# Placement of the first pair's softmax exponentials in the ScalarE prologue of a hand-synchronised LoRA FFN kernel

A Trainium2 kernel in raw Bass, reviewed for correctness before it was run.

## The reference

~~~python
import numpy as np
import jax
import jax.numpy as jnp
def _softmax(x, axis=-1):
    return jax.nn.softmax(x, axis=axis)
def _gelu(x):
    return jax.nn.gelu(x, approximate=True)
def _silu(x):
    return jax.nn.silu(x)
def _sigmoid(x):
    return jax.nn.sigmoid(x)
def _layernorm(x, axis=-1, eps=1e-05):
    m = jnp.mean(x, axis=axis, keepdims=True)
    v = jnp.var(x, axis=axis, keepdims=True)
    return (x - m) / jnp.sqrt(v + eps)
def _scatter_add(tgt, idx, src, axis=0):
    return tgt.at[idx].add(src)
def _segment_sum(src, seg, n):
    return jax.ops.segment_sum(src, seg, n)
kernel_name = 'mk_adaln_ffn_d1_seqx_r2_6c5863'
def setup_inputs(seed: int=0):
    np.random.seed(seed)
    _w = jnp.asarray
    def _rec_inputs():
        import jax
        import jax.numpy as jnp
        _rk = jax.random.key(seed)
        x = -0.000125 + 0.9999 * jax.random.normal(jax.random.fold_in(_rk, 1), (8, 512, 2048), jnp.float32)
        _lenS = 512 - jax.random.randint(jax.random.fold_in(_rk, 7), (8,), 0, max(1, 512 // 4) + 1, jnp.int32)
        _lenS2 = 512 - jax.random.randint(jax.random.fold_in(_rk, 8), (8,), 0, max(1, 512 // 4) + 1, jnp.int32)
        itok_B_3_7 = jax.random.randint(jax.random.fold_in(_rk, 11), (8,), 3, 8, jnp.int32)
        return (x, itok_B_3_7)
    x, itok_B_3_7 = _rec_inputs()
    def _L0_cond_setup():
        import jax, jax.numpy as jnp
        import numpy as np
        RANK = 16
        ALPHA = 16.0
        SCALING = ALPHA / RANK
        N_ADAPTERS = 8
        IN_F = 2048
        OUT_F = 2048
        BATCH = 4
        SEQ = 1024
        key = jax.random.key(seed)
        kx, ka, kb, ki = jax.random.split(key, 4)
        x = jax.random.normal(kx, (BATCH, SEQ, IN_F), dtype=jnp.float32)
        A = jax.random.normal(ka, (N_ADAPTERS, OUT_F, RANK), dtype=jnp.float32) * 0.02
        B = jax.random.normal(kb, (N_ADAPTERS, RANK, IN_F), dtype=jnp.float32) * 0.02
        adapter_ids = jax.random.randint(ki, (BATCH,), 0, N_ADAPTERS, dtype=jnp.int32)
        return {'x': x, 'A': A, 'B': B, 'adapter_ids': adapter_ids}
    _L0_cond_all = _L0_cond_setup()
    _L0_cond_in = {k: v for k, v in _L0_cond_all.items() if k in ('A', 'B')}
    del _L0_cond_all
    def _L0_ffn_setup():
        import jax, jax.numpy as jnp
        import numpy as np
        import math
        B, S, IN, OUT = (4, 1024, 2048, 2048)
        E, R, K = (8, 64, 128)
        SCALE = 64.0 / 64.0
        MULTIPLIER = 1.0
        key = jax.random.key(seed)
        ks = jax.random.split(key, 6)
        return {'x': jax.random.normal(ks[0], (B, S, IN), jnp.float32), 'W_org': jax.random.normal(ks[1], (OUT, IN), jnp.float32) * 0.02, 'lora_down': jax.random.normal(ks[2], (E, IN, R), jnp.float32) * 0.02, 'lora_up': jax.random.normal(ks[3], (E, R, OUT), jnp.float32) * 0.02, 'lora_keys': jax.random.normal(ks[4], (E, K), jnp.float32), 'Wq': jax.random.normal(ks[5], (K, IN), jnp.float32) * 0.02}
    _L0_ffn_all = _L0_ffn_setup()
    _L0_ffn_in = {k: v for k, v in _L0_ffn_all.items() if k in ('W_org', 'lora_down', 'lora_up', 'lora_keys', 'Wq')}
    del _L0_ffn_all
    return {'x': x, 'itok_B_3_7': itok_B_3_7, 'L0_cond_A': _L0_cond_in['A'], 'L0_cond_B': _L0_cond_in['B'], 'L0_ffn_W_org': _L0_ffn_in['W_org'], 'L0_ffn_lora_down': _L0_ffn_in['lora_down'], 'L0_ffn_lora_up': _L0_ffn_in['lora_up'], 'L0_ffn_lora_keys': _L0_ffn_in['lora_keys'], 'L0_ffn_Wq': _L0_ffn_in['Wq']}
def reference(x, itok_B_3_7, L0_cond_A, L0_cond_B, L0_ffn_W_org, L0_ffn_lora_down, L0_ffn_lora_up, L0_ffn_lora_keys, L0_ffn_Wq):
    import jax
    import jax.numpy as jnp
    def _L0_cond_ref(x, A, B, adapter_ids):
        import jax, jax.numpy as jnp
        import numpy as np
        RANK = 16
        ALPHA = 16.0
        SCALING = ALPHA / RANK
        N_ADAPTERS = 8
        IN_F = 2048
        OUT_F = 2048
        BATCH = 4
        SEQ = 1024
        B_sel = B[adapter_ids]
        A_sel = A[adapter_ids]
        Bx = jnp.einsum('bni,bri->bnr', x, B_sel)
        out = jnp.einsum('bnr,bor->bno', Bx, A_sel)
        return out * SCALING
    def _L0_ffn_ref(x, W_org, lora_down, lora_up, lora_keys, Wq):
        import jax, jax.numpy as jnp
        import numpy as np
        import math
        B, S, IN, OUT = (4, 1024, 2048, 2048)
        E, R, K = (8, 64, 128)
        SCALE = 64.0 / 64.0
        MULTIPLIER = 1.0
        base = jnp.einsum('bsi,oi->bso', x, W_org)
        q = jnp.einsum('bi,ki->bk', x.mean(axis=1), Wq)
        scores = jnp.einsum('bk,ek->be', q, lora_keys) / math.sqrt(K)
        coeffs = jax.nn.softmax(scores, axis=-1)
        h = jnp.einsum('bsi,eir->bser', x, lora_down)
        delta = jnp.einsum('be,bser,ero->bso', coeffs, h, lora_up)
        return base + delta * (SCALE * MULTIPLIER)
    x = x + _L0_ffn_ref(_L0_cond_ref(x, L0_cond_A, L0_cond_B, itok_B_3_7), L0_ffn_W_org, L0_ffn_lora_down, L0_ffn_lora_up, L0_ffn_lora_keys, L0_ffn_Wq)
    return x
_drawn_inputs = setup_inputs
def setup_inputs(seed=0):
    import zlib
    import numpy as np
    out = dict(_drawn_inputs(seed))
    spreads = {}
    factors = {'L0_ffn_lora_down': 8.0, 'L0_ffn_lora_up': 8.0, 'L0_ffn_lora_keys': 8.0, 'L0_ffn_Wq': 8.0}
    for name, (base, spread) in spreads.items():
        noise = np.random.default_rng([zlib.crc32(name.encode()), seed]).standard_normal(out[name].shape)
        drawn = base * np.exp(spread * noise) if base else spread * noise
        out[name] = jnp.asarray(drawn.astype(out[name].dtype))
    for name, factor in factors.items():
        out[name] = (out[name] * factor).astype(out[name].dtype)
    return out
~~~

## The kernel before

This version deadlocked:

~~~text
DeadlockException: Deadlock detected!
simulate(): machine quiescent with 55 timeline(s) still parked — deadlock:
  core 0 I-1490: parked on SemWait { wait: SyncWait { sync_type: semaphore, id: 142, ant_name: Some("halves_used"), wait_mode: sem_ge_imm, wait_value: Some(27), wait_reg: None }, receive_overhead_ns: 8 }
  core 0 I-1492: parked on DeviceAcquire { device: Engine { engine: Activation, component: WAIT_STAGE }, role: OTHER, parts: DeviceParts { mask: 65535, mode: 0 } }
  core 0 I-1494: parked on DeviceAcquire { device: Engine { engine: Activation, component: WAIT_STAGE }, role: OTHER, parts: DeviceParts { mask: 65535, mode: 0 } }
  core 0 I-1496: parked on DeviceAcquire { device: Engine { engine: Activation, component: WAIT_STAGE }, role: OTHER, parts: DeviceParts { mask: 65535, mode: 0 } }
  core 0 I-2103: parked on SemWait { wait: SyncWait { sync_type: semaphore, id: 166, ant_name: Some("exp_done"), wait_mode: sem_ge_imm, wait_value: Some(1), wait_reg: None }, receive_overhead_ns: 7 }
  core 0 I-2105: parked on DeviceAcquire { device: Engine { engine: DVE, component: WAIT_STAGE }, role: OTHER, parts: DeviceParts { mask: 65535, mode: 0 } }
  core 0 I-2107: parked on DeviceAcquire { device: Engine { engine: DVE, component: WAIT_STAGE }, role: OTHER, parts: DeviceParts { mask: 65535, mode: 0 } }
  core 0 I-2109: parked on DeviceAcquire { device: Engine { engine: DVE, component: WAIT_STAGE }, role: OTHER, parts: DeviceParts { mask: 65535, mode: 0 } }
[cut]
~~~

~~~python
import concourse.bass as bass
from concourse import mybir
from contextlib import ExitStack
F32 = mybir.dt.float32
F32R = mybir.dt.float32r
BF16 = mybir.dt.bfloat16
ALU = mybir.AluOpType
ACT = mybir.ActivationFunctionType
AX = mybir.AxisListType
P = 128
PRODUCTS = ((0, 0), (0, 1), (1, 0), (0, 2), (2, 0), (1, 1), (1, 2), (2, 1))
def lora_ffn(nc, x, ids, a_tab, b_tab, w_cat, up, keys_t, ident, sel_x, sel_m, y):
    NB, _, _, S = x.shape
    C = x.shape[2]
    R = a_tab.shape[3]
    O = up.shape[2]
    ER = w_cat.shape[2] - O - P
    KE = ER // P
    E = keys_t.shape[1]
    K = keys_t.shape[0]
    NA = a_tab.shape[0]
    PAIRS = NB // 2
    OJ = O // S
    CW = w_cat.shape[2]
    WCH = 2
    WP = C // WCH
    WRING = 3
    XP = 4
    XC = C // XP
    LAST = PAIRS - 1
    SPLIT = [c for c in range(C) if c % XC != 1]
    NS = len(SPLIT)
    SCORE_SCALE = 1.0 / (S * float(K) ** 0.5)
    NPROD = len(PRODUCTS)
    assert NPROD * R == P and 2 * R * OJ == P and E // 2 == KE
    ctx = ExitStack()
    with ctx:
        def sb(name, shape, dt):
            return ctx.enter_context(nc.sbuf_tensor(name, shape, dt))
        def pb(name, shape, dt=F32):
            return ctx.enter_context(nc.psum_tensor(name, shape, dt))
        def sem(name):
            return ctx.enter_context(nc.semaphore(name))
        xs = sb("xs", [P, 4 * C * S], F32)
        xv = xs[:, :].rearrange("p (s c t) -> p s c t", s=4, c=C)
        up_sb = sb("up_sb", [P, KE, O], F32)
        pw = sb("pw", [P, PAIRS, S], F32)
        gt = sb("gt", [P, KE, NB * R], F32)
        b_raw = [sb(f"b_raw{i}", [P, C * R], F32) for i in range(2)]
        b_split = [sb(f"b_split{i}", [P, C // 2, 2, 2, R], F32R) for i in range(2)]
        x_high = [sb(f"x_high{n}", [P, S], F32R) for n in range(2)]
        x_low = [sb(f"x_low{n}", [P, S], F32R) for n in range(2)]
        scratch = sb("scratch", [P, C * P], F32)
        a_ord = scratch[:, :].rearrange("p (c m) -> p c m", c=C)
        m_slots = [scratch[:, i * C * P // 2:(i + 1) * C * P // 2].bitcast(BF16) for i in range(2)]
        x_part = [sb(f"x_part{i}", [3 * 32, S], BF16) for i in range(2)]
        x_f = sb("x_f", [64, S], F32)
        x_full, x_rest = x_f[0:R, :], x_f[32:32 + R, :]
        x_slots = [sb(f"x_slots{i}", [P, S], BF16) for i in range(2)]
        m_rest = sb("m_rest", [P, S], F32)
        m_part = [sb(f"m_part{k}", [P, S], BF16) for k in range(3)]
        g_scaled = sb("g_scaled", [P, KE, 2, R], F32)
        selx_sb = sb("selx_sb", [3 * 32, P], BF16)
        selm_sb = sb("selm_sb", [P, 3, 2, P], BF16)
        ident_sb = m_part[0][:, :].bitcast(F32)[:, 0:P]
        wat_sb = m_part[1][:, :].bitcast(F32)[:, 0:NB * R]
        keys_sb = sb("keys_sb", [P, E], F32)
        ka = sb("ka", [R, NB, E], F32)
        ones = sb("ones", [R, P], F32)
        x_sum = [sb(f"x_sum{i}", [R, 1], F32) for i in range(2)]
        sum_wide = [sb(f"sum_wide{i}", [R, P], F32) for i in range(2)]
        smax = sb("smax", [P, 2], F32)
        sdif = sb("sdif", [P, 2, E], F32)
        sexp = sb("sexp", [P, 2, E], F32)
        ssum = sb("ssum", [P, 2], F32)
        srec = sb("srec", [P, 2], F32)
        coef = sdif
        a_raw = xs[:, C * S:C * S + NB * C * R].rearrange("p (b c r) -> p b c r", b=NB, c=C)
        w_ring = xs[:, 2 * C * S:2 * C * S + WRING * WCH * CW].rearrange(
            "p (n c m) -> p n c m", n=WRING, c=WCH)
        bx_ps = [pb(f"bx_ps{i}", [P, S]) for i in range(2)]
        m_ps = pb("m_ps", [P, S])
        sel_ps = [pb(f"sel_ps{i}", [P, S]) for i in range(2)]
        y_ps = [pb(f"y_ps{i}", [P, S]) for i in range(3)]
        NY = len(y_ps)
        p_ps = [y_ps[0], y_ps[1], y_ps[2], sel_ps[0]]
        g_ps, wat_ps = sel_ps[1], m_ps
        const_in = sem("const_in")
        a_in = sem("a_in")
        b_in = [sem(f"b_in{i}") for i in range(2)]
        up_in = sem("up_in")
        w_in = [sem(f"w_in{i}") for i in range(WRING)]
        x_in = [[sem(f"x_in{i}_{k}") for k in range(XP)] for i in range(2)]
        stored = [[sem(f"stored{i}_{k}") for k in range(XP)] for i in range(2)]
        ones_set = sem("ones_set")
        parts_cleared = sem("parts_cleared")
        a_ordered = sem("a_ordered")
        w_used = sem("w_used")
        g_copied = sem("g_copied")
        wat_copied = sem("wat_copied")
        pw_act = sem("pw_act")
        pw_dve = sem("pw_dve")
        gt_mm = sem("gt_mm")
        ka_mm = sem("ka_mm")
        gt_copied = sem("gt_copied")
        ka_copied = sem("ka_copied")
        b_high_done = [sem(f"b_high_done{i}") for i in range(2)]
        b_ready = [sem(f"b_ready{i}") for i in range(2)]
        high_done = sem("high_done")
        low_done = sem("low_done")
        halves_used = sem("halves_used")
        bx_done = [sem(f"bx_done{i}") for i in range(2)]
        xc_done = [sem(f"xc_done{i}") for i in range(2)]
        xf_done = [sem(f"xf_done{i}") for i in range(2)]
        x1_done = [sem(f"x1_done{i}") for i in range(2)]
        wide_done = [sem(f"wide_done{i}") for i in range(2)]
        xr_done = [sem(f"xr_done{i}") for i in range(2)]
        x2_done = [sem(f"x2_done{i}") for i in range(2)]
        x3_done = [sem(f"x3_done{i}") for i in range(2)]
        xsel_mm = [sem(f"xsel_mm{i}") for i in range(2)]
        x_slots_done = [sem(f"x_slots_done{i}") for i in range(2)]
        scores_mm = sem("scores_mm")
        max_done = sem("max_done")
        dif_done = sem("dif_done")
        exp_done = sem("exp_done")
        sum_done = sem("sum_done")
        rec_done = sem("rec_done")
        coef_done = sem("coef_done")
        g_scaled_done = sem("g_scaled_done")
        delta_mm = sem("delta_mm")
        mf_done = sem("mf_done")
        m1_done = sem("m1_done")
        mr_done = sem("mr_done")
        m2_done = sem("m2_done")
        m3_done = sem("m3_done")
        msel_mm = sem("msel_mm")
        m_slots_done = sem("m_slots_done")
        y_mm = sem("y_mm")
        y_added = sem("y_added")
        block = ctx.enter_context(nc.Block())
        def slot_of(pair, i):
            return (pair % 2) * 2 + i
        def chunks(pair, i, c, n=1):
            return xs[:, bass.ds((slot_of(pair, i) * C + c) * S, n * S)]
        @block.sync
        def _(sp):
            def load_x(pair, i):
                for k in range(XP):
                    sp.dma_start(chunks(pair, i, k * XC, XC),
                                 x_rows(x, pair, i, k)).then_inc(x_in[i][k], 16)
            def x_rows(t, pair, i, k):
                return t[bass.ds(pair * 2 + i, 1), :, k * XC:(k + 1) * XC, :].rearrange(
                    "b p c t -> (b p) (c t)")
            _, adapter = nc.values_load_multi_w_load_instructions(
                ids[0:1, 0:NB], engines=[mybir.EngineType.SP], min_val=0, max_val=NA - 1)
            for b in range(NB):
                sp.dma_start(a_raw[:, b, :, :].rearrange("p c r -> p (c r)"),
                             a_tab[bass.ds(adapter[b], 1), :, :, :].rearrange("a p c r -> (a p) (c r)")
                             ).then_inc(a_in, 16)
            def load_w(n):
                sp.dma_start(w_ring[:, n % WRING, :, :].rearrange("p c m -> p (c m)"),
                             w_cat[:, n * WCH:(n + 1) * WCH, :].rearrange("p c m -> p (c m)")
                             ).then_inc(w_in[n % WRING], 16)
            def load_b(pair, i):
                if pair > 0:
                    sp.wait_ge(bx_done[i], pair)
                b = pair * 2 + i
                sp.dma_start(b_raw[i][:, :],
                             b_tab[bass.ds(adapter[b], 1), :, :, :].rearrange("a p c r -> (a p) (c r)")
                             ).then_inc(b_in[i], 16)
            load_w(0)
            load_b(0, 0)
            load_b(0, 1)
            for dst, src in ((ident_sb, ident), (keys_sb[:, :], keys_t),
                             (selx_sb[:, :], sel_x), (selm_sb[:, :, :, :], sel_m)):
                sp.dma_start(dst, src).then_inc(const_in, 16)
            for n in range(1, WP):
                if n >= WRING:
                    sp.wait_ge(w_used, n - WRING + 1)
                load_w(n)
            load_x(0, 0)
            sp.wait_ge(a_ordered, XP)
            load_x(0, 1)
            sp.dma_start(up_sb[:, :, :], up).then_inc(up_in, 16)
            sp.wait_ge(w_used, WP)
            for i in range(2):
                load_b(1, i)
                for k in range(XP):
                    sp.wait_ge(x_in[i][k], 16)
                load_x(1, i)
            def store(b, k):
                pair, i = b // 2, b % 2
                sp.wait_ge(y_added, b * C + (k + 1) * XC)
                sp.dma_start(x_rows(y, pair, i, k), chunks(pair, i, k * XC, XC)).then_inc(stored[i][k], 16)
            def reload(b, k):
                pair, i = b // 2, b % 2
                if k == 0:
                    load_b(pair, i)
                sp.wait_ge(stored[i][k], (pair - 1) * 16)
                sp.wait_ge(x_in[i][k], pair * 16)
                sp.dma_start(chunks(pair, i, k * XC, XC),
                             x_rows(x, pair, i, k)).then_inc(x_in[i][k], 16)
            for b in range(NB):
                for k in range(XP):
                    if 4 <= b + 3 < NB:
                        reload(b + 3, k)
                    store(b, k)
            for i in range(2):
                for k in range(XP):
                    sp.wait_ge(stored[i][k], 16 * PAIRS)
        @block.tensor
        def _(pe):
            for n in range(WP):
                pe.wait_ge(w_in[n % WRING], 16 * (n // WRING + 1))
                for cc in range(WCH):
                    c = n * WCH + cc
                    if c % XC == 0:
                        pe.wait_ge(a_ordered, c // XC + 1)
                    w = w_ring[:, n % WRING, cc, :]
                    on = dict(start=(c == 0), stop=(c == C - 1))
                    for j in range(OJ):
                        nc.tensor.matmul(p_ps[j][:, :], a_ord[:, c, :], w[:, j * S:(j + 1) * S], **on)
                    nc.tensor.matmul(g_ps[:, :], a_ord[:, c, :], w[:, O:O + ER], **on)
                    last = nc.tensor.matmul(wat_ps[:, 0:NB * R], w[:, O + ER:CW], a_ord[:, c, :], **on)
                last.then_inc(w_used, 1)
            def bx(pair, i, first, end):
                if first == 0:
                    pe.wait_ge(b_ready[i], pair + 1)
                for c in range(first * XC, end * XC):
                    if c in SPLIT:
                        n = SPLIT.index(c)
                        pe.wait_ge(low_done, (pair * 2 + i) * NS + n + 1)
                        b2 = b_split[i][:, :, :, :, :].rearrange("p q h c r -> p (q h c r)")
                        at = (c // 2 * 4 + c % 2) * R
                        for half in (x_high, x_low):
                            mm = nc.tensor.matmul(bx_ps[i][0:48, :], b2[:, at:at + 48], half[n % 2][:, :],
                                                  start=(c == 0 and half is x_high),
                                                  stop=(c == C - 1 and half is x_low))
                        if c < C - 1:
                            mm.then_inc(halves_used, 1)
                    else:
                        pe.wait_ge(x_in[i][c // XC], pair * 16 + 16)
                        mm = nc.tensor.matmul(bx_ps[i][0:R, :], b_raw[i][:, c * R:(c + 1) * R],
                                              chunks(pair, i, c), start=False, stop=False)
                if end == XP:
                    mm.then_inc(bx_done[i], 1)
            bx(0, 0, 0, XP)
            pe.wait_ge(const_in, 16 * 4)
            pe.wait_ge(g_copied, 1)
            for k in range(KE):
                mm = nc.tensor.transpose(g_ps[:, k * P:(k + 1) * P], m_rest[:, k * P:(k + 1) * P],
                                         ident_sb)
            mm.then_inc(gt_mm, 1)
            pe.wait_ge(wat_copied, 1)
            for b in range(NB):
                mm = nc.tensor.matmul(wat_ps[0:R, b * E:(b + 1) * E], wat_sb[:, b * R:(b + 1) * R],
                                      keys_sb[:, :], start=True, stop=True)
            mm.then_inc(ka_mm, 1)
            bx(0, 1, 0, XP)
            pe.wait_ge(pw_act, 2 * PAIRS)
            pe.wait_ge(pw_dve, 2 * PAIRS)
            pe.wait_ge(gt_copied, 1)
            pe.wait_ge(ka_copied, 1)
            pe.wait_ge(up_in, 16)
            def select_x(pair, i):
                pe.wait_ge(x3_done[i], pair + 1)
                nc.tensor.matmul(sel_ps[i][:, :], selx_sb[:, :], x_part[i][:, :],
                                 start=True, stop=True).then_inc(xsel_mm[i], 1)
            def scores(pair):
                for i in range(2):
                    pe.wait_ge(wide_done[i], pair + 1)
                    mm = nc.tensor.matmul(m_ps[:, i * E:(i + 1) * E], sum_wide[i][:, :],
                                          ka[:, bass.ds(pair * 2 + i, 1), :].rearrange("r b e -> r (b e)"),
                                          start=True, stop=True)
                mm.then_inc(scores_mm, 1)
            def delta(pair, first, end):
                if first == 0:
                    pe.wait_ge(g_scaled_done, pair * 2 + 2)
                for k in range(first, end):
                    for j in range(OJ):
                        mm = nc.tensor.matmul(m_ps[2 * R * j:2 * R * (j + 1), :],
                                              g_scaled[:, k, :, :].rearrange("p i r -> p (i r)"),
                                              up_sb[:, k, j * S:(j + 1) * S],
                                              start=(k == 0), stop=(k == KE - 1))
                if end == KE:
                    mm.then_inc(delta_mm, 1)
            def select_m(pair):
                pe.wait_ge(m3_done, pair + 1)
                for i in range(2):
                    for j in range(OJ):
                        n = i * OJ + j
                        if n < 2:
                            pe.wait_ge(x_slots_done[n], pair + 1)
                        else:
                            pe.wait_ge(m_slots_done, pair * 2 * OJ + n - 1)
                        for k in range(3):
                            rows = slice(2 * R * j, 2 * R * (j + 1))
                            mm = nc.tensor.matmul(sel_ps[n % 2][:, :], selm_sb[rows, k, i, :],
                                                  m_part[k][rows, :], start=(k == 0), stop=(k == 2))
                        mm.then_inc(msel_mm, 1)
            def update(pair, n):
                i, c = n // C, n % C
                if c % 4 == 0:
                    pe.wait_ge(m_slots_done, pair * 2 * OJ + i * OJ + c // 4 + 1)
                if n >= NY:
                    pe.wait_ge(y_added, pair * 2 * C + n - NY + 1)
                nc.tensor.matmul(y_ps[n % NY][:, :], m_slots[i][:, c * P:(c + 1) * P],
                                 x_slots[i][:, :], start=True, stop=True).then_inc(y_mm, 1)
            def batch_updates(pair, i, between):
                for k in range(C // 4):
                    for n in range(4):
                        update(pair, i * C + k * 4 + n)
                    between(k)
            def next_bx(pair):
                return lambda k: bx(pair, 1, k - 1, k) if k else None
            def step(pair, more):
                batch_updates(pair, 0, next_bx(pair + 1))
                bx(pair + 1, 1, XP - 1, XP)
                select_x(pair + 1, 0)
                scores(pair + 1)
                batch_updates(pair, 1, lambda k: delta(pair + 1, k - 1, k) if k else None)
                delta(pair + 1, KE - 1, KE)
                select_x(pair + 1, 1)
                if more:
                    bx(pair + 2, 0, 0, XP)
                select_m(pair + 1)
            scores(0)
            bx(1, 0, 0, XP)
            select_x(0, 0)
            delta(0, 0, KE)
            select_x(0, 1)
            select_m(0)
            with pe.Fori(0, PAIRS - 2) as g:
                step(g, True)
            step(PAIRS - 2, False)
            for i in range(2):
                batch_updates(LAST, i, lambda k: None)
        @block.scalar
        def _(act):
            def high_half(pair, i, n):
                c = SPLIT[n]
                if n == 0 or c // XC != SPLIT[n - 1] // XC:
                    act.wait_ge(x_in[i][c // XC], pair * 16 + 16)
                before = (pair * 2 + i) * (NS - 1)
                if n >= 2:
                    act.wait_ge(halves_used, before + n - 1)
                elif i == 1:
                    act.wait_ge(bx_done[0], pair + 1) if n == 1 else act.wait_ge(halves_used, before)
                elif not (isinstance(pair, int) and pair == 0):
                    act.wait_ge(bx_done[1], pair + 0) if n == 1 else act.wait_ge(halves_used, before)
                nc.scalar.copy(x_high[n % 2][:, :], chunks(pair, i, c)).then_inc(high_done, 1)
            def x_parts(pair, i):
                act.wait_ge(bx_done[i], pair + 1)
                if i == 1:
                    act.wait_ge(x3_done[0], pair + 1)
                elif not (isinstance(pair, int) and pair == 0):
                    act.wait_ge(x3_done[1], pair + 0)
                nc.scalar.copy(x_full, bx_ps[i][0:R, :]).then_inc(xc_done[i], 1)
                act.wait_ge(xf_done[i], pair + 1)
                nc.scalar.activation(x_part[i][0:R, :], x_full, ACT.Copy,
                                     accum_out=x_sum[i][:, :]).then_inc(x1_done[i], 1)
                act.wait_ge(x1_done[i], pair + 1)
                nc.scalar.mul(sum_wide[i][:, :], ones[:, :], x_sum[i][:, :]).then_inc(wide_done[i], 1)
                act.wait_ge(xr_done[i], pair + 1)
                nc.scalar.copy(x_part[i][32:32 + R, :], x_rest).then_inc(x2_done[i], 1)
            def x_to_slots(pair, i):
                act.wait_ge(xsel_mm[i], pair + 1)
                nc.scalar.copy(x_slots[i][:, :], sel_ps[i][:, :]).then_inc(x_slots_done[i], 1)
            def exponentials(pair):
                act.wait_ge(dif_done, pair + 1)
                nc.scalar.activation(sexp[:, :, :], sdif[:, :, :], ACT.Exp,
                                     scale=SCORE_SCALE).then_inc(exp_done, 1)
            def m_to_slots(pair):
                for n in range(2 * OJ):
                    act.wait_ge(msel_mm, pair * 2 * OJ + n + 1)
                    nc.scalar.copy(m_slots[n // OJ][:, (n % OJ) * S:(n % OJ + 1) * S],
                                   sel_ps[n % 2][:, :]).then_inc(m_slots_done, 1)
            def all_high(pair, i):
                for n in range(NS):
                    high_half(pair, i, n)
            def m_parts(pair, beside):
                beside(0)
                beside(1)
                act.wait_ge(mf_done, pair + 1)
                nc.scalar.copy(m_part[0][:, :], m_rest[:, :]).then_inc(m1_done, 1)
                beside(2)
                act.wait_ge(mr_done, pair + 1)
                nc.scalar.copy(m_part[1][:, :], m_rest[:, :]).then_inc(m2_done, 1)
                for n in range(3, NS):
                    beside(n)
            def step(pair, more):
                all_high(pair + 1, 1)
                x_parts(pair + 1, 1)
                x_to_slots(pair + 1, 0)
                exponentials(pair + 1)
                x_to_slots(pair + 1, 1)
                m_parts(pair + 1, (lambda n: high_half(pair + 2, 0, n)) if more else (lambda n: None))
                if more:
                    x_parts(pair + 2, 0)
                m_to_slots(pair + 1)
            all_high(0, 0)
            act.wait_ge(ones_set, 1)
            act.wait_ge(parts_cleared, 2)
            x_parts(0, 0)
            for j in range(OJ // 2):
                for g in range(PAIRS):
                    nc.scalar.copy(pw[2 * R * j:2 * R * (j + 1), g, :],
                                   p_ps[j][2 * R * g:2 * R * (g + 1), :]).then_inc(pw_act, 1)
            all_high(0, 1)
            x_parts(0, 1)
            all_high(1, 0)
            x_to_slots(0, 0)
            exponentials(0)
            x_parts(1, 0)
            m_parts(0, lambda n: None)
            x_to_slots(0, 1)
            m_to_slots(0)
            with act.Fori(0, PAIRS - 2) as g:
                step(g, True)
            step(PAIRS - 2, False)
        @block.vector
        def _(dve):
            nc.vector.memset(ones[:, :], 1.0).then_inc(ones_set, 1)
            dve.wait_ge(a_in, 16 * NB)
            for k in range(XP):
                cs = slice(k * XC, (k + 1) * XC)
                nc.vector.tensor_copy(a_ord[:, cs, :].rearrange("p c (b r) -> p c b r", b=NB),
                                      a_raw[:, :, cs, :].rearrange("p b c r -> p c b r")).then_inc(a_ordered, 1)
            def b_halves(pair, i):
                dve.wait_ge(b_in[i], pair * 16 + 16)
                raw = b_raw[i][:, :].rearrange("p (q c r) -> p q c r", c=2, r=R)
                high, low = b_split[i][:, :, 0, :, :], b_split[i][:, :, 1, :, :]
                nc.vector.tensor_copy(high, raw).then_inc(b_high_done[i], 1)
                dve.wait_ge(b_high_done[i], pair + 1)
                nc.vector.tensor_tensor(low, raw, high.bitcast(F32), ALU.subtract).then_inc(b_ready[i], 1)
            def low_half(pair, i, n):
                count = (pair * 2 + i) * NS + n + 1
                dve.wait_ge(high_done, count)
                nc.vector.tensor_tensor(x_low[n % 2][:, :], chunks(pair, i, SPLIT[n]),
                                        x_high[n % 2][:, :].bitcast(F32), ALU.subtract).then_inc(low_done, 1)
            def low_piece(pair, i, k):
                for n in range(NS):
                    if SPLIT[n] // XC == k:
                        low_half(pair, i, n)
            def all_low(pair, i):
                for n in range(NS):
                    low_half(pair, i, n)
            def x_rests(pair, i):
                dve.wait_ge(xc_done[i], pair + 1)
                nc.vector.tensor_tensor(x_full, bx_ps[i][32:32 + R, :], x_full, ALU.add).then_inc(xf_done[i], 1)
                dve.wait_ge(x1_done[i], pair + 1)
                nc.vector.tensor_tensor(x_rest, x_full, x_part[i][0:R, :], ALU.subtract).then_inc(xr_done[i], 1)
                dve.wait_ge(x2_done[i], pair + 1)
                nc.vector.tensor_tensor(x_part[i][64:64 + R, :], x_rest, x_part[i][32:32 + R, :],
                                        ALU.subtract).then_inc(x3_done[i], 1)
            def coefficients(pair):
                dve.wait_ge(scores_mm, pair + 1)
                s = m_ps[:, 0:2 * E].rearrange("p (i e) -> p i e", i=2)
                nc.vector.reduce_max(smax[:, :], s, AX.X).then_inc(max_done, 1)
                dve.wait_ge(max_done, pair + 1)
                nc.vector.tensor_tensor(sdif[:, :, :], s, smax[:, :].unsqueeze(2).broadcast_to([P, 2, E]),
                                        ALU.subtract).then_inc(dif_done, 1)
                dve.wait_ge(exp_done, pair + 1)
                nc.vector.reduce_sum(ssum[:, :], sexp[:, :, :], AX.X).then_inc(sum_done, 1)
                dve.wait_ge(sum_done, pair + 1)
                nc.vector.reciprocal(srec[:, :], ssum[:, :]).then_inc(rec_done, 1)
                dve.wait_ge(rec_done, pair + 1)
                nc.vector.tensor_tensor(coef[:, :, :], sexp[:, :, :], srec[:, :].unsqueeze(2).broadcast_to([P, 2, E]),
                                        ALU.mult).then_inc(coef_done, 1)
                dve.wait_ge(coef_done, pair + 1)
                ce = coef[:, :, :].rearrange("p i (k h) -> p k i h", h=2)
                for h in range(2):
                    rows = slice(h * P // 2, (h + 1) * P // 2)
                    g_in = gt[rows, :, bass.ds(pair * (2 * R), 2 * R)].rearrange("p k (i r) -> p k i r", i=2)
                    nc.vector.tensor_tensor(g_scaled[rows, :, :, :], g_in,
                                            ce[rows, :, :, h].unsqueeze(3).broadcast_to([P // 2, KE, 2, R]),
                                            ALU.mult).then_inc(g_scaled_done, 1)
            def m_rests(pair, beside):
                beside(0)
                beside(1)
                dve.wait_ge(delta_mm, pair + 1)
                nc.vector.tensor_tensor(m_rest[:, :], m_ps[:, :],
                                        pw[:, bass.ds(pair, 1), :].rearrange("p g t -> p (g t)"),
                                        ALU.add).then_inc(mf_done, 1)
                beside(2)
                dve.wait_ge(m1_done, pair + 1)
                nc.vector.tensor_tensor(m_rest[:, :], m_rest[:, :], m_part[0][:, :],
                                        ALU.subtract).then_inc(mr_done, 1)
                beside(3)
                dve.wait_ge(m2_done, pair + 1)
                nc.vector.tensor_tensor(m_part[2][:, :], m_rest[:, :], m_part[1][:, :],
                                        ALU.subtract).then_inc(m3_done, 1)
            def add_update(pair, n):
                dve.wait_ge(y_mm, pair * 2 * C + n + 1)
                xc = chunks(pair, n // C, n % C)
                nc.vector.tensor_tensor(xc, y_ps[n % NY][:, :], xc, ALU.add).then_inc(y_added, 1)
            def add_updates(pair, i, between):
                for k in range(C // 4):
                    for n in range(4):
                        add_update(pair, i * C + k * 4 + n)
                    between(k)
            b_halves(0, 0)
            b_halves(0, 1)
            dve.wait_ge(w_used, WP)
            nc.vector.tensor_copy(m_rest[:, :], g_ps[:, :]).then_inc(g_copied, 1)
            nc.vector.tensor_copy(wat_sb, wat_ps[:, 0:NB * R]).then_inc(wat_copied, 1)
            all_low(0, 0)
            dve.wait_ge(parts_cleared, 2)
            x_rests(0, 0)
            for j in range(OJ // 2, OJ):
                for g in range(PAIRS):
                    nc.vector.tensor_copy(pw[2 * R * j:2 * R * (j + 1), g, :],
                                          p_ps[j][2 * R * g:2 * R * (g + 1), :]).then_inc(pw_dve, 1)
            dve.wait_ge(gt_mm, 1)
            nc.vector.tensor_copy(gt[:, :, :].rearrange("p k m -> p (k m)"), g_ps[:, :]).then_inc(gt_copied, 1)
            dve.wait_ge(ka_mm, 1)
            nc.vector.tensor_copy(ka[:, :, :].rearrange("r b e -> r (b e)"),
                                  wat_ps[0:R, 0:NB * E]).then_inc(ka_copied, 1)
            all_low(0, 1)
            x_rests(0, 1)
            b_halves(1, 0)
            for n in range(4):
                low_half(1, 0, n)
            dve.wait_ge(gt_copied, 1)
            dve.wait_ge(pw_act, 2 * PAIRS)
            dve.wait_ge(pw_dve, 2 * PAIRS)
            coefficients(0)
            for n in range(4, NS):
                low_half(1, 0, n)
            x_rests(1, 0)
            b_halves(1, 1)
            m_rests(0, lambda n: None)
            def step(pair, more):
                add_updates(pair, 0, lambda k: low_piece(pair + 1, 1, k - 1) if k else None)
                low_piece(pair + 1, 1, XP - 1)
                x_rests(pair + 1, 1)
                if more:
                    b_halves(pair + 2, 0)
                coefficients(pair + 1)
                add_updates(pair, 1, lambda k: None)
                m_rests(pair + 1, (lambda n: low_half(pair + 2, 0, n)) if more else (lambda n: None))
                if more:
                    for n in range(4, NS):
                        low_half(pair + 2, 0, n)
                    x_rests(pair + 2, 0)
                    b_halves(pair + 2, 1)
            with dve.Fori(0, PAIRS - 2) as g:
                step(g, True)
            step(PAIRS - 2, False)
            for i in range(2):
                add_updates(LAST, i, lambda k: None)
        @block.gpsimd
        def _(pool):
            for i in range(2):
                nc.gpsimd.memset(x_part[i][:, :], 0.0).then_inc(parts_cleared, 1)
def kernel(**inputs):
    import numpy as np
    import ml_dtypes
    import concourse.bacc as bacc
    from concourse.bass_utils import run_bass_kernel_spmd
    x = np.asarray(inputs["x"])
    ids = np.asarray(inputs["itok_B_3_7"])
    A = np.asarray(inputs["L0_cond_A"])
    B = np.asarray(inputs["L0_cond_B"])
    W = np.asarray(inputs["L0_ffn_W_org"])
    down = np.asarray(inputs["L0_ffn_lora_down"])
    up = np.asarray(inputs["L0_ffn_lora_up"])
    keys = np.asarray(inputs["L0_ffn_lora_keys"])
    Wq = np.asarray(inputs["L0_ffn_Wq"])
    NB, S, D = x.shape
    NA, R = A.shape[0], A.shape[2]
    C = D // P
    E, _, RE = down.shape
    K = Wq.shape[0]
    def by_chunk(t):
        return t.reshape(C, P, -1).transpose(1, 0, 2)
    sel_x = np.zeros((3 * 32, P), ml_dtypes.bfloat16)
    sel_m = np.zeros((P, 3, 2, P), ml_dtypes.bfloat16)
    for s, (mp, xp) in enumerate(PRODUCTS):
        for r in range(R):
            sel_x[xp * 32 + r, s * R + r] = 1
            for i in range(2):
                sel_m[i * R + r::2 * R, mp, i, s * R + r] = 1
    arrays = {
        "x": x.reshape(NB, S, C, P).transpose(0, 3, 2, 1),
        "ids": ids.reshape(1, NB),
        "a_tab": A.reshape(NA, C, P, R).transpose(0, 2, 1, 3),
        "b_tab": B.reshape(NA, R, C, P).transpose(0, 3, 2, 1),
        "w_cat": np.concatenate([by_chunk(W.T), by_chunk(down.transpose(1, 0, 2).reshape(D, E * RE)),
                                 by_chunk(Wq.T)], axis=2),
        "up": up.reshape(E * RE // P, P, D).transpose(1, 0, 2),
        "keys_t": keys.T,
        "ident": np.eye(P, dtype=np.float32),
        "sel_x": sel_x,
        "sel_m": sel_m,
    }
    nc = bacc.Bacc("TRN2", target_bir_lowering=False, num_devices=1)
    args = {}
    for name in arrays:
        arrays[name] = np.ascontiguousarray(arrays[name])
        args[name] = nc.dram_tensor(f"in_{name}", arrays[name].shape,
                                    mybir.dt.from_np(arrays[name].dtype), kind="ExternalInput").ap()
    out = nc.dram_tensor("out_y", (NB, P, C, S), F32, kind="ExternalOutput").ap()
    lora_ffn(nc, *args.values(), out)
    r = run_bass_kernel_spmd(nc, [{f"in_{n}": a for n, a in arrays.items()}], core_ids=[0])
    y = r.results[0]["out_y"]
    return y.transpose(0, 3, 2, 1).reshape(NB, S, D)
~~~

## The change

The VectorE prologue subtracts four low halves of batch (1, 0), then runs the first pair's softmax coefficients, then handles the remaining halves. The change puts the ScalarE prologue in the same order: four high halves, the exponentials for pair 0, then the other eight high halves. The two engines should then meet at `exp_done` without either holding the other up, and the steady loop is left as it was.

~~~diff
--- before.py
+++ after.py
@@ -407,11 +407,14 @@
                     nc.scalar.copy(pw[2 * R * j:2 * R * (j + 1), g, :],
                                    p_ps[j][2 * R * g:2 * R * (g + 1), :]).then_inc(pw_act, 1)
             all_high(0, 1)
             x_parts(0, 1)
-            all_high(1, 0)
+            for n in range(4):
+                high_half(1, 0, n)
+            exponentials(0)
+            for n in range(4, NS):
+                high_half(1, 0, n)
             x_to_slots(0, 0)
-            exponentials(0)
             x_parts(1, 0)
             m_parts(0, lambda n: None)
             x_to_slots(0, 1)
             m_to_slots(0)
~~~

## The check

The check is the build for the chip, then a run in the instruction-level simulator with its race detector on. The run must end, and the outputs must be finite and agree with the reference within bounds. The ways it can end:

A. it passes
B. a data race: two accesses to the same memory (SBUF, PSUM or DRAM) that nothing orders, a PSUM bank conflict among them
C. a semaphore race: a wait that different increments can meet, or an increment or clear that is not ordered with a wait and can change what the wait sees
D. deadlock or hang: instructions wait on each other for ever, whether the build finds the cycle, the simulator stops, or the run times out
E. NaN or inf turns up in an output or on the way
F. wrong values: finite, but they differ from the reference by more than the check allows
G. a read of memory that was never written or still holds another tile's data, or an access out of bounds
H. the build refuses the kernel: no space, an operand or instruction that the hardware rules do not allow, or a check of the builder such as low-precision accumulation
I. the chip stops the program with an error

## The review, before the run

Constants: `PAIRS`=4, `C`=16, `NS`=12, `OJ`=4, `NY`=3. Each batch gives 11 `halves_used` increments, and its twelfth use signals `bx_done`.

**The old cycle.** ScalarE waited for `halves_used` ≥ 27, which is n=6 of batch (1,0): 22+6-1. That needs TensorE to use n=4, whose low half VectorE makes only after `coefficients(0)`. That call waited on `exp_done`, and ScalarE came to the exponentials only after all twelve high halves.

**The new prologue.** High halves 0 and 1 need `halves_used` ≥ 22 and `bx_done[1]` ≥ 1, both complete after `bx(0, 1, 0, XP)`. High halves 2 and 3 need 23 and 24, so TensorE must have used n=0 and n=1. Their low halves precede `coefficients(0)`, and `scores(0)` precedes `bx(1, 0, 0, XP)`. VectorE then reaches `dif_done`, ScalarE answers with `exp_done`, and both go on to n=4..11. High half 4 needs 25, so n=2 must be used; its low half is already made. The cycle is gone.

**Rest of the prologue, not reached before.**
- `select_x(0, 0)` feeds `x_to_slots(0, 0)`, and `delta(0, 0, KE)` needs `g_scaled_done` ≥ 2, which `coefficients(0)` supplies.
- `m_parts(0)` needs `mf_done`, which follows `delta_mm`. `select_x(0, 1)` needs only `x3_done[1]`.
- `x_parts(1, 0)` overwrites `sum_wide[0]` after `dif_done`, hence after `scores_mm`. It overwrites `x_part[0]` after the `xsel_mm[0]` wait.

**Loop, g=0,1, then `step(2, False)`.**
- Updates and low pieces interleave alike on TensorE and VectorE: eight updates, piece 0, four updates, piece 1, and so on. `high_half` n waits for the use of n-2, which the current or an earlier piece provides.
- During the softmax TensorE can issue updates 16..18, since `y_added` has reached 16 within the pair. It then waits for VectorE, which needs only `exp_done`.
- In `m_parts`/`m_rests`, high 2 needs n=0 used. Low 0 and low 1 come before the `delta_mm` wait, and TensorE enters `bx(pair+2, 0)` right after `select_x(pair+1, 1)`. Nothing closes a cycle.
- Sync queue: `load_b(2, 0)` sits behind `store(0, 3)`, which needs `y_added` ≥ 16; VectorE has 16 before `b_halves(2, 0)`. `load_b(3, 0)` needs 48, and 48 are present. In the last step `reload(7, 1..3)` sit behind stores needing 68, 72 and 76, while low pieces 1..3 follow 76, 80 and 80 adds.

**Buffers reused.**
- `bx_ps[i]`: the next `bx` on it follows a wait on `x3_done[i]`, or on `wide_done` in the prologue.
- `m_ps`: scores, softmax reads, delta and `m_rests` are ordered by `scores_mm`, `g_scaled_done`, `delta_mm` and `m3_done`.
- `x_slots[i]` is rewritten after `xsel_mm[i]`, which TensorE issues after that batch's updates. `m_slots` is likewise guarded by `msel_mm`.
- `xs`: reloads wait on `stored[i][k]`. The `w_ring` and `a_raw` aliases are guarded by `w_used` and `a_ordered`.
- DMA semaphores: no intermediate `stored` or `x_in` wait has a later transfer in flight on the same semaphore.

**Least trust.** Two PSUM reuses have no direct count. `select_x(pair+1, 0)` rewrites `sel_ps[0]` though TensorE has not waited for `m_slots_done` to cover copy n=6. It is ordered through `low_done` and `high_done`, because `all_high` follows `m_to_slots` on ScalarE. Updates 0..2 of a new pair rewrite `y_ps` after adds 29..31, ordered by `m3_done` from the same VectorE stream. The Trainium skill's tensor-engine page describes ScalarE and VectorE as strict FIFO, so both hold.

**Numerics and layout.** The 48-column slice of `b_split` puts high products in rows 0:16 and low products in 32:48; the middle rows are never read. Eight products of three bf16 parts omit only the smallest, (2,2). `x_part` gaps are zeroed. Same-engine reads after writes (`x_sum`, `smax`, `ssum`, `srec`, `coef`, `m_rest`) all have a wait. The edit adds no kind of instruction and no storage, so the build should be unaffected.

A 86%, B 4%, C 1%, D 3%, E 1%, F 3%, G 1%, H 0.5%, I 0.5%.

Forecast: A.

## The result

The version passed the check.

## Why

The earlier run and the passing run differ only in the ScalarE prologue, so that order decides.

**Earlier code order.** On ScalarE, `all_high(1, 0)` came first, then `x_to_slots(0, 0)`, then `exponentials(0)`. On VectorE, `low_half(1, 0, n)` for n = 0..3 comes first, then `coefficients(0)`, then the low halves for n = 4..11. On TensorE, `scores(0)` comes first, then `bx(1, 0, 0, XP)`, then `select_x(0, 0)`.

**The cycle.** The log shows Activation parked on `halves_used` ≥ 27 and DVE parked on `exp_done` ≥ 1. Batches (0, 0) and (0, 1) give 22 increments, because the twelfth split chunk, c = 15, signals `bx_done` instead. From `act.wait_ge(halves_used, before + n - 1)`, 27 is high half 6, which needs chunk n = 4 used. TensorE then waits for `low_done` ≥ 29, and VectorE had made 28. The low half it lacked stands behind `coefficients(0)`, which needed the exponentials behind that high half. TensorE's own parked line is cut from the log; its place follows from the code.

**Why four works.** High halves 0 to 3 need `halves_used` of at most 24 and `bx_done[1]` ≥ 1, all available before the softmax. VectorE's fourth low half needs `high_done` ≥ 28, which the fourth high half supplies. By these counts four, five or six high halves before `exponentials(0)` would do. With three, VectorE would wait for `high_done` while ScalarE waited for `dif_done`. With seven, the old cycle would return. Neither was run.

**The second half of the move.** `x_to_slots(0, 0)` waits for `xsel_mm[0]`, which TensorE raises only after all of `bx(1, 0, 0, XP)`, hence after low halves 4..11. Had it stayed in front of `exponentials(0)`, splitting the high halves alone would still have deadlocked (not run). The change puts it after all twelve.

**Softmax buffers.** `exponentials(0)` still waits for `dif_done`, and `coef = sdif` is overwritten only after the `exp_done` wait. Bringing the call forward therefore exposes neither `sdif` nor `sexp`.

**Reuse of `sel_ps[0]`.** The loop's `select_x(pair + 1, 0)` has no direct wait for the seventh copy of `m_to_slots(pair)`. It follows `bx(pair + 1, 1, ...)`, whose `low_done` needs `high_done` from `all_high(pair + 1, 1)`, queued on ScalarE after those copies. Moving `m_to_slots(pair)` behind `all_high(pair + 1, 1)` would not merely remove that order: `bx(pair + 1, 1, ...)` stands behind `select_m(pair)`, which waits for `m_slots_done`, so by the counts it would deadlock (not run).

**Reuse of `y_ps`.** Updates 0..2 of a pair skip the `y_added` wait because of `if n >= NY`. The wait `pe.wait_ge(m3_done, pair + 1)` covers them, since `m_rests` follows `add_updates(pair, 1, ...)` on VectorE.

**Reloads.** In `step(2, False)`, `reload(7, 1)` to `reload(7, 3)` stand behind stores that need 68, 72 and 76 adds. Low pieces 1 to 3 come after 76, 80 and 80, so none of these three pieces makes VectorE wait for a load that its own later adds must release.

**Not settled.** The pass shows no race, hang or out-of-bounds value in one simulated run. It gives no margin on the error bound, and it does not show how much time the engines lose waiting at the softmax.

## On a chip

No run on a chip is shown. The reuse of `sel_ps[0]` and of `y_ps` at a pair boundary rests on ScalarE and VectorE keeping their queue order, which the Trainium skill's page "TensorE: Matmul & The Clock Gate" gives as strict FIFO. Should that order not hold for completion, the skill's page "PSUM — Partial Sum Buffer" says that two engines in one bank and quadrant at the same time raise an error and can give wrong data.

## The review in hindsight

The forecast was right. The deciding step was to put numbers on the parked wait: "22+6-1" makes it high half 6, and `coefficients(0)` stands between VectorE's fourth and fifth low halves. The review then counted the new order the same way and went on through the prologue code that the deadlocked run had not completed, the loop trips and the sync queue, which the earlier run could not vouch for.

One omission is real, though harmless here. The review says ScalarE "came to the exponentials only after all twelve high halves". `x_to_slots(0, 0)` also stood in front of them, and its `xsel_mm[0]` depends on the same blocked low halves. A change that split the high halves and left that call in place would have needed this second count to be caught. The review also did not work out that, by the counts above, four to six high halves is the whole range that closes no cycle here, which would have shown how much room the chosen split has.

## What to carry to other kernels

When two engines hand each other work through a short ring and also meet at another point, count how many ring steps each engine runs before that meeting. Too many steps on the producer's side, or too few, can each close a cycle. After moving one wait past a blockage, check every other wait still in front of the moved call for a path back to the same blocked work. Then trace the code beyond the old deadlock, since a run that stopped there says nothing about what follows.
